# A change to a kernel

A Trainium2 kernel in raw Bass. Each change is traced through the code before it is run; then its result is given, and at the end why.

## The inputs

From the reference program:

~~~python
kernel_name = 'mk_adj_resnorm_d2_adj_r2_98bf58'
~~~

The reference program's inputs, by name, type and shape:

~~~text
x: float32 [4096, 128]
adj: float32 [4096, 4096]
L0_gnn_W: float32 [128, 128]
L0_gnn_attn_src: float32 [8, 16]
L0_gnn_attn_dst: float32 [8, 16]
L0_gnn_edge_W: float32 [8, 1]
L0_gnn_edge_b: float32 [8]
L0_gnn_fuse_W: float32 [128, 128]
L0_gnn_fuse_b: float32 [128]
L0_gnn_ln_g: float32 [128]
L0_gnn_ln_b: float32 [128]
L1_gnn_H_v: float32 [128, 1]
~~~

## The kernel

This version passes the check below. Lines that stand in the diff are not repeated here, as marked.

~~~python
from contextlib import ExitStack
import concourse.bass as bass
# ... lines 3 to 8 stand in the diff
RMAX = bass.bass_isa.ReduceOp.max
P = 128
N = 4096
F = 128
H = 8
D = F // H
HP = 32
HG = P // HP
NG = H // HG
NT = N // P
IB = 1024
NB = N // IB
HALF = 512
NH = IB // HALF
TB = IB // P
XW = 132
CH = 512
NC = N // CH
TC = CH // P
ALPHA = 0.2
# ... lines 29 to 68 stand in the diff
        d_max = sb("d_max", [P, H])
        d_top = sb("d_top", [P, H])
# ... lines 71 to 112 stand in the diff
        var_ready = sem("var_ready")
        std_ready = sem("std_ready")
# ... lines 115 to 129 stand in the diff
            sp.dma_start(w_sb[:, :], w).then_inc(consts_in, 16)
# ... lines 131 to 162 stand in the diff
                    pool.wait_ge(hid_mm, tt * 2 + q + 1)
                    nc.gpsimd.tensor_copy(xT_tile[:, q, :], xT_all[:, bass.ds(tt * 2 * P + q * P, P)]).then_inc(xT_tile_ready, 1)
            pool.wait_ge(d_max_ready, 1)
            nc.gpsimd.partition_all_reduce(d_top[:, :], d_max[:, :], P, RMAX).then_inc(d_top_ready, 1)
            pool.wait_ge(score_max_ready, 1)
            nc.gpsimd.partition_all_reduce(score_top[:, 1:2], score_top[:, 0:1], P, RMAX).then_inc(score_top_ready, 1)
# ... lines 169 to 276 stand in the diff
            for n in range(3):
                if n == 2:
# ... lines 279 to 373 stand in the diff
                return v.unsqueeze(2).to_broadcast([P, NT, F])
            def row(n):
                return rows_sb[:, n, :].unsqueeze(1).to_broadcast([P, NT, F])
            def normalise(dst, n):
                link(nc.vector.tensor_reduce(stat[:, 0, :], tiles(y_all), AX.X, ALU.add))
                link(nc.vector.tensor_scalar(stat[:, 0, :], stat[:, 0, :], 1.0 / F, None, ALU.mult))
                link(nc.vector.tensor_tensor(tiles(y_all), tiles(y_all), wide(stat[:, 0, :]), ALU.subtract))
                link(nc.vector.tensor_tensor(sq_all, y_all, y_all, ALU.mult))
                link(nc.vector.tensor_reduce(stat[:, 1, :], tiles(sq_all), AX.X, ALU.add))
# ... lines 383 to 395 stand in the diff
            nc.vector.tensor_reduce(score_top[:, 0:1], stat[:, 4, :], AX.X, ALU.max).then_inc(score_max_ready, 1)
# ... lines 397 to 424 stand in the diff
    import concourse.bacc as bacc
    from concourse import mybir as _mybir
    from concourse.bass_utils import run_bass_kernel_spmd
    x, adj, w, fuse_w = (np.asarray(a) for a in (x, adj, L0_gnn_W, L0_gnn_fuse_W))
    adj_t = adj.T.reshape(NT, P, NB, IB).transpose(2, 0, 1, 3).reshape(NB * NT * P, IB)
    attn = np.zeros((F, 2 * H), x.dtype)
    for h in range(H):
        attn[h * D:(h + 1) * D, h] = np.asarray(L0_gnn_attn_src)[h]
        attn[h * D:(h + 1) * D, H + h] = np.asarray(L0_gnn_attn_dst)[h]
    fuse = np.zeros((HG, HP, NG, F), x.dtype)
    fuse[:, 0:D] = fuse_w.T.reshape(NG, HG, D, F).transpose(1, 2, 0, 3)
    select = np.zeros((P, P), x.dtype)
    for c in range(HG):
# ... lines 438 to 445 stand in the diff
    args.append(nc.dram_tensor("out", x.shape, _mybir.dt.from_np(x.dtype), kind="ExternalOutput").ap())
    gnn_kernel(nc, *args)
    return run_bass_kernel_spmd(nc, [arrays], core_ids=[0]).results[0]["out"]
~~~

## The check

Each version is built for the chip and then run in the instruction-level simulator with its race detector on. The run must end, and the outputs must be finite and agree with the reference within bounds. A version can fail by a data race, a semaphore race, a deadlock, NaN or inf, wrong values, a read of memory that it has not written, or a refusal by the build. The simulator fills memory that was never written with NaN and refuses most reads of bytes that still belong to an earlier tile. The race detector takes semaphore waits and drains, with what follows from them, as order. Queue order serves between TensorE's matmuls and transposes, except in the row-tile case below; on another engine it does not order a compute instruction's write after an earlier compute instruction's read, whatever the distance. It also counts as data races, when nothing orders them, two engines on one PSUM bank and 32-partition quadrant, reads included; two matmuls from different row tiles of one tiling mode into one bank and quadrant; and two Pool instructions in which different Q7 cores both read or both write the same 16 partitions, the cores being counted from each operand's start partition. A wait on an engine's compute instruction covers its earlier compute instructions. Most reads of SBUF or PSUM bytes last written under another tensor's name are refused, padding included.

## Change 1, to the kernel above

~~~diff
--- before.py
+++ after.py
@@ -3,6 +3,7 @@
 from concourse import mybir
 F32 = mybir.dt.float32
 U32 = mybir.dt.uint32
+F32R = mybir.dt.float32r
 ALU = mybir.AluOpType
 ACT = mybir.ActivationFunctionType
 AX = mybir.AxisListType
@@ -29,40 +30,56 @@
 EPS = 1e-5
 NO_EDGE = -float(2.0 ** 100)
 W_MIN = 1e-25
-def gnn_kernel(nc, xT, x, adjT, wT, w, attn, edge, fuse, rows, select, out):
+QR = HP + H
+RING = 8
+ES = 4
+CONSTS = 10
+AGG0 = 2 * NG
+SC0 = 2
+def gnn_kernel(nc, xT, x, adjT, wT, w, attn, edge, edge_col, fuse, rows, select, pick, ident, out):
+    z_rows = nc.dram_tensor("z_rows", [H, N], F32, kind="Internal").ap()
+    z_inv_rows = nc.dram_tensor("z_inv_rows", [H, N], F32, kind="Internal").ap()
     with ExitStack() as ctx:
         def sb(name, shape, dt=F32):
             return ctx.enter_context(nc.sbuf_tensor(name, shape, dt))
         def sem(name):
             return ctx.enter_context(nc.semaphore(name))
         adj_in = sb("adj_in", [P, 2, IB])
-        no_edge = sb("no_edge", [P, IB])
-        signed = sb("signed", [P, 2, 2 * IB])
-        low = sb("low", [P, 2, IB])
+        pos = sb("pos", [P, IB])
+        hi = sb("hi", [P, 2, 2 * IB], F32R)
+        lo = sb("lo", [P, 2, IB], F32R)
+        fifth = sb("fifth", [P, NT * XW])
+        fifth_v = fifth[:, 0:4 * IB].rearrange("p (q n) -> p q n", q=2)
+        x1 = fifth[:, :].rearrange("p (t c) -> p t c", c=XW)
         big = sb("big", [P, 2 * H * IB])
         weights = big[:, :].rearrange("p (s h n) -> p s h n", s=2, h=H)
         xT_all = big[:, 0:N]
+        pick_in = big[:, N:N + H * P].rearrange("p (h n) -> p h n", h=H)
+        q_all = big[0:QR, 2 * N:3 * N]
         y_all = big[:, 0:N]
         sq_all = big[:, N:2 * N]
         x_all = big[:, 2 * N:3 * N]
         e_all = big[:, 3 * N:4 * N].rearrange("p (s n) -> p s n", s=4)
-        s_rows = sb("s_rows", [P, H * IB])
-        x1 = s_rows[:, 0:NT * XW].rearrange("p (t c) -> p t c", c=XW)
+        q_rows = sb("q_rows", [P, N], F32R)
         hid = sb("hid", [P, NT * F])
         agg = sb("agg", [P, NG, N])
-        xT_blk = sb("xT_blk", [P, IB])
+        ring = agg[:, :, :].rearrange("p g (s n) -> p (g s) n", n=IB)
         xT_tile = sb("xT_tile", [P, 2, P])
         h_tile = sb("h_tile", [P, 2, H, HP])
         proj = sb("proj", [P, F + H])
         w_sb = sb("w_sb", [P, F])
         attn_sb = sb("attn_sb", [P, 2 * H])
-        src_dst = sb("src_dst", [P, 2 * H])
+        src_cols = sb("src_cols", [P, QR])
         edge_sb = sb("edge_sb", [P, 2, H])
+        col_sb = sb("col_sb", [QR, 2])
+        col_w = sb("col_w", [QR, 3])
         w_abs = sb("w_abs", [P, H])
         w_inv = sb("w_inv", [P, H])
-        s_scale = sb("s_scale", [P, H])
-        s_bias = sb("s_bias", [P, H])
-        w_sign = sb("w_sign", [1, H], U32)
+        w_sign = sb("w_sign", [P, H], U32)
+        w_sgn = sb("w_sgn", [P, H])
+        signed_id = sb("signed_id", [P, H, P], F32R)
+        pick_sb = sb("pick_sb", [P, H, P], F32R)
+        ident_sb = sb("ident_sb", [P, P])
         d_all = sb("d_all", [P, NT * H])
         up_bias = sb("up_bias", [P, NT * H])
         exp_bias = sb("exp_bias", [P, NT * H])
@@ -71,42 +88,53 @@
         fuse_sb = sb("fuse_sb", [P, NG, F])
         rows_sb = sb("rows_sb", [P, 4, F])
         sel_sb = sb("sel_sb", [P, P])
-        z_inv = no_edge[:, :].rearrange("p (g n) -> p g n", g=NG)
-        agg_n = low[:, 0, :].rearrange("p (g n) -> p g n", g=NG)
+        z_sb = sb("z_sb", [P, H * N // P])
         z1_fix = sb("z1_fix", [P, TB])
+        agg_n = adj_in
         stat = sb("stat", [P, 8, NT])
         score_top = sb("score_top", [P, 2])
         ps = ctx.enter_context(nc.psum_tensor("ps", [P, 8, HALF], F32))
         acc = ps[:, 0:NG * NH, :].rearrange("p (g b) n -> p g b n", b=NH)
+        z_ps = ps[:, NG * NH:8, :].rearrange("p (s b) n -> p s b n", b=NH)
         consts_in = sem("consts_in")
         xT_in = sem("xT_in")
-        xT_blk_in = sem("xT_blk_in")
-        xT_blk_free = sem("xT_blk_free")
         x_in = sem("x_in")
-        adj_in_sem = [sem("adj_in_even"), sem("adj_in_odd")]
+        adj_arrived = [sem(f"adj_arrived_{q}") for q in range(2)]
         adj_free = sem("adj_free")
         src_dst_mm = sem("src_dst_mm")
         proj_ready = sem("proj_ready")
         xT_tile_ready = sem("xT_tile_ready")
         hid_mm = sem("hid_mm")
+        hid_copied = sem("hid_copied")
         hid_ready = sem("hid_ready")
+        heads_ready = sem("heads_ready")
+        q_mm = sem("q_mm")
+        q_scaled = sem("q_scaled")
+        q_ready = sem("q_ready")
         vec = sem("vec")
         d_max_ready = sem("d_max_ready")
         d_top_ready = sem("d_top_ready")
         setup_ready = sem("setup_ready")
-        s_mm = sem("s_mm")
-        s_ready = sem("s_ready")
         h_tile_ready = sem("h_tile_ready")
         no_edge_ready = sem("no_edge_ready")
         pos_ready = sem("pos_ready")
-        neg_ready = sem("neg_ready")
-        low_ready = sem("low_ready")
+        hi_ready = sem("hi_ready")
+        abs_ready = sem("abs_ready")
+        lo_ready = sem("lo_ready")
+        fifth_ready = sem("fifth_ready")
+        fifth_neg_ready = sem("fifth_neg_ready")
+        z_mm = sem("z_mm")
         score_ready = sem("score_ready")
         weight_ready = sem("weight_ready")
         agg_mm = sem("agg_mm")
         agg_ready = sem("agg_ready")
         zeroed = sem("zeroed")
-        z_mm = sem("z_mm")
+        z_out = sem("z_out")
+        z_in = sem("z_in")
+        z_inv_ready = sem("z_inv_ready")
+        z_inv_out = sem("z_inv_out")
+        z_inv_in = sem("z_inv_in")
+        spread_mm = sem("spread_mm")
         agg_n_ready = sem("agg_n_ready")
         y_mm = sem("y_mm")
         y_ready = sem("y_ready")
@@ -115,15 +143,16 @@
         score_max_ready = sem("score_max_ready")
         score_top_ready = sem("score_top_ready")
         x1_ready = sem("x1_ready")
+        ring_arrived = [sem(f"ring_arrived_{q}") for q in range(RING)]
+        ring_free = sem("ring_free")
         e_raw = sem("e_raw")
         e_ready = sem("e_ready")
         l1_mm = sem("l1_mm")
+        l1_z = sem("l1_z")
         l1_out = sem("l1_out")
+        out_ready = sem("out_ready")
         stored = sem("stored")
-        vec_out = sem("vec_out")
-        half_ready = sem("half_ready")
-        z_inv_ready = sem("z_inv_ready")
-        z1_ready = sem("z1_ready")
+        STEPS = NB * NT
         block = ctx.enter_context(nc.Block())
         @block.sync
         def _(sp):
@@ -131,32 +160,46 @@
             sp.dma_start(attn_sb[:, :], attn).then_inc(consts_in, 16)
             sp.dma_start(proj[:, 0:F], wT).then_inc(consts_in, 16)
             sp.dma_start(edge_sb[:, :, :], edge.partition_broadcast(P)).then_inc(consts_in, 16)
+            sp.dma_start(col_sb[:, :], edge_col).then_inc(consts_in, 16)
             sp.dma_start(fuse_sb[:, :, :], fuse).then_inc(consts_in, 16)
             sp.dma_start(rows_sb[:, :, :], rows.partition_broadcast(P)).then_inc(consts_in, 16)
             sp.dma_start(sel_sb[:, :], select).then_inc(consts_in, 16)
+            sp.dma_start(ident_sb[:, :], ident).then_inc(consts_in, 16)
+            sp.dma_start(pick_in, pick).then_inc(consts_in, 16)
             sp.dma_start(xT_all, xT).then_inc(xT_in, 16)
-            with sp.Fori(0, NB) as ib:
-                sp.wait_ge(xT_blk_free, ib + 1)
-                sp.dma_start(xT_blk[:, :], xT[:, bass.ds(ib * IB, IB)]).then_inc(xT_blk_in, 16)
-                with sp.Fori(0, NT // 2) as jj:
-                    for q in range(2):
-                        k = ib * NT + jj * 2 + q
-                        sp.wait_ge(adj_free, k + 1)
-                        sp.dma_start(adj_in[:, q, :], adjT[bass.ds(k * P, P), :]).then_inc(adj_in_sem[q], 16)
-            sp.wait_ge(agg_mm, 2 + NB * NT)
+            with sp.Fori(0, STEPS // 2) as kk:
+                for q in range(2):
+                    sp.wait_ge(adj_free, kk * 2 + q + 1)
+                    sp.dma_start(adj_in[:, q, :], adjT[bass.ds(kk * 2 * P + q * P, P), :]).then_inc(adj_arrived[q], 16)
+            sp.wait_ge(adj_free, STEPS + 1)
+            sp.dma_start(adj_in[:, 0, :], adjT[0:P, :]).then_inc(adj_arrived[0], 16)
+            sp.wait_ge(agg_mm, AGG0 + NG * STEPS)
             sp.dma_start(x_all.rearrange("p (t f) -> p t f", f=F), x.rearrange("(t p) f -> p t f", p=P)).then_inc(x_in, 16)
-            with sp.Fori(0, NB * NT // 2) as kk:
-                for q in range(2):
-                    sp.wait_ge(adj_free, NB * NT + kk * 2 + q + 1)
-                    sp.dma_start(adj_in[:, q, :], adjT[bass.ds(kk * 2 * P + q * P, P), :]).then_inc(adj_in_sem[q], 16)
-            sp.wait_ge(vec_out, 1)
-            sp.dma_start(out.rearrange("(t p) f -> p t f", p=P), y_all.rearrange("p (t f) -> p t f", f=F)).then_inc(stored, 16)
+            sp.wait_ge(agg_ready, 1 + NB * NG * NH)
+            for g in range(NG):
+                sp.dma_start(z_rows[g * HG:(g + 1) * HG, :], agg[D:P:HP, g, :]).then_inc(z_out, 16)
+            sp.wait_ge(z_out, NG * 16)
+            sp.dma_start(z_sb[:, :], z_rows.rearrange("h (a b) -> (h a) b", b=H * N // P)).then_inc(z_in, 16)
+            sp.wait_ge(z_inv_ready, 1)
+            sp.dma_start(z_inv_rows.rearrange("h (a b) -> (h a) b", b=H * N // P), z_sb[:, :]).then_inc(z_inv_out, 16)
+            sp.wait_ge(z_inv_out, 16)
+            for g in range(NG):
+                sp.dma_start(agg[D:P:HP, g, :], z_inv_rows[g * HG:(g + 1) * HG, :]).then_inc(z_inv_in, 16)
+            sp.wait_ge(y_ready, 1 + NC)
+            with sp.Fori(0, STEPS // RING) as kk:
+                for q in range(RING):
+                    sp.wait_ge(ring_free, kk * RING + q + 1)
+                    sp.dma_start(ring[:, q, :], adjT[bass.ds(kk * (RING * P) + q * P, P), :]).then_inc(ring_arrived[q], 16)
+            sp.wait_ge(out_ready, 1)
+            sp.dma_start(out.rearrange("(t p) f -> p t f", p=P), sq_all.rearrange("p (t f) -> p t f", f=F)).then_inc(stored, 16)
             sp.wait_ge(stored, 16)
         @block.gpsimd
         def _(pool):
             nc.gpsimd.memset(h_tile[:, :, :, :], 0.0).then_inc(zeroed, 1)
-            pool.wait_ge(zeroed, 1)
+            nc.gpsimd.memset(src_cols[:, :], 0.0).then_inc(zeroed, 1)
+            pool.wait_ge(zeroed, 2)
             nc.gpsimd.memset(h_tile[:, :, :, D:D + 1], 1.0).then_inc(zeroed, 1)
+            nc.gpsimd.memset(q_rows[:, :].bitcast(F32), 0.0).then_inc(zeroed, 1)
             pool.wait_ge(xT_in, 16)
             with pool.Fori(0, NT // 2) as tt:
                 for q in range(2):
@@ -169,108 +212,140 @@
         @block.tensor
         def _(pe):
             pe.sem_inc(hid_mm, 2)
-            pe.sem_inc(xT_blk_free, 1)
-            pe.sem_inc(agg_mm, 2)
-            pe.wait_ge(consts_in, 7 * 16)
+            pe.sem_inc(agg_mm, AGG0)
+            pe.sem_inc(z_mm, H)
+            pe.sem_inc(y_mm, 1)
+            pe.sem_inc(l1_mm, ES)
+            pe.wait_ge(consts_in, CONSTS * 16)
             nc.tensor.matmul(ps[:, 0, 0:2 * H], w_sb[:, :], attn_sb[:, :], start=True, stop=True).then_inc(src_dst_mm, 1)
-            pe.wait_ge(proj_ready, 2)
+            pe.wait_ge(proj_ready, 3)
             with pe.Fori(0, NT // 2) as tt:
                 for q in range(2):
                     pe.wait_ge(xT_tile_ready, tt * 2 + q + 1)
                     pe.wait_ge(hid_ready, tt * 2 + q + 1)
                     nc.tensor.matmul(ps[:, q, 0:F + H], xT_tile[:, q, :], proj[:, :], start=True, stop=True).then_inc(hid_mm, 1)
+            for c in range(N // HALF):
+                if c >= 4:
+                    pe.wait_ge(q_scaled, c - 3)
+                nc.tensor.matmul(ps[0:QR, 4 + c % 4, :], src_cols[:, :], xT_all[:, c * HALF:(c + 1) * HALF],
+                                 start=True, stop=True).then_inc(q_mm, 1)
+            sign = [pe.snap(nc.tensor.value_load(w_sign[0:1, h:h + 1], min_val=0, max_val=1) * IB) for h in range(H)]
             pe.wait_ge(hid_ready, NT + 2)
-            pe.wait_ge(zeroed, 2)
+            pe.wait_ge(zeroed, 3)
+            pe.wait_ge(q_ready, 3)
+            pe.wait_ge(setup_ready, 1)
             with pe.Fori(0, NB) as ib:
-                pe.wait_ge(xT_blk_in, ib * 16 + 16)
-                for n in range(H * NH):
-                    h, b = divmod(n, NH)
-                    pe.wait_ge(s_ready, ib * (H * NH) + n + 1)
-                    last = nc.tensor.matmul(ps[:, 4 + n % 4, :], src_dst[:, h:h + 1].to_broadcast([P, P]),
-                                            xT_blk[:, b * HALF:(b + 1) * HALF], start=True, stop=True)
-                    last.then_inc(s_mm, 1)
-                pe.wait_ge(s_mm, (ib + 1) * (H * NH))
-                pe.sem_inc(xT_blk_free, 1)
-                pe.wait_ge(agg_ready, ib * (NG * NH))
-                def step(k, q, start, stop):
+                def sums(k, q, h):
+                    s = h % 2
+                    if h == 0:
+                        pe.wait_ge(abs_ready, k + 1)
+                        pe.wait_ge(lo_ready, k + 1)
+                    pe.wait_ge(score_ready, k * H + h + 1)
+                    for b in range(NH):
+                        nc.tensor.matmul(z_ps[:, s, b, :], signed_id[:, h, :], hi[:, q, bass.ds(sign[h] + b * HALF, HALF)], start=True, stop=False)
+                        nc.tensor.matmul(z_ps[:, s, b, :], signed_id[:, h, :], lo[:, q, b * HALF:(b + 1) * HALF], start=False, stop=False)
+                    for b in range(NH):
+                        last = nc.tensor.matmul(z_ps[:, s, b, :], pick_sb[:, h, :], q_rows[:, bass.ds(ib * IB + b * HALF, HALF)], start=False, stop=True)
+                    last.then_inc(z_mm, 1)
+                def gather(k, q, g, start, stop):
                     pe.wait_ge(h_tile_ready, k + 1)
-                    for g in range(NG):
-                        pe.wait_ge(weight_ready, k * H + (g + 1) * HG)
-                        for b in range(NH):
-                            for c in range(HG):
-                                last = nc.tensor.matmul(acc[c * HP:(c + 1) * HP, g, b, :], h_tile[:, q, g * HG + c, :],
-                                                        weights[:, q, g * HG + c, b * HALF:(b + 1) * HALF],
-                                                        start=start, stop=stop)
+                    pe.wait_ge(weight_ready, k * H + (g + 1) * HG)
+                    for b in range(NH):
+                        for c in range(HG):
+                            last = nc.tensor.matmul(acc[c * HP:(c + 1) * HP, g, b, :], h_tile[:, q, g * HG + c, :],
+                                                    weights[:, q, g * HG + c, b * HALF:(b + 1) * HALF],
+                                                    start=start, stop=stop)
                     last.then_inc(agg_mm, 1)
-                step(ib * NT, 0, True, False)
-                step(ib * NT + 1, 1, False, False)
+                def step(k, q, start=False, stop=False, second=False):
+                    for h in range(H // 2):
+                        sums(k, q, h)
+                    if not start:
+                        gather(k - 1, 1 - q, 1, second, False)
+                    for h in range(H // 2, H):
+                        sums(k, q, h)
+                    if start:
+                        pe.wait_ge(agg_ready, 1 + ib * (NG * NH))
+                    gather(k, q, 0, start, stop)
+                    if stop:
+                        gather(k, q, 1, False, True)
+                step(ib * NT, 0, start=True)
+                step(ib * NT + 1, 1, second=True)
                 with pe.Fori(1, NT // 2 - 1) as jj:
                     for q in range(2):
-                        step(ib * NT + jj * 2 + q, q, False, False)
-                step(ib * NT + NT - 2, 0, False, False)
-                step(ib * NT + NT - 1, 1, False, True)
-            pe.wait_ge(agg_ready, NB * NG * NH)
+                        step(ib * NT + jj * 2 + q, q)
+                step(ib * NT + NT - 2, 0)
+                step(ib * NT + NT - 1, 1, stop=True)
+            pe.wait_ge(z_inv_in, NG * 16)
             with pe.Fori(0, NC) as c:
-                pe.wait_ge(agg_n_ready, c)
+                pe.wait_ge(agg_n_ready, c + 1)
                 for g in range(NG):
                     last = nc.tensor.matmul(ps[:, g, :], sel_sb[:, :], agg[:, g, bass.ds(c * CH, CH)], start=True, stop=True)
-                last.then_inc(z_mm, 1)
-                pe.wait_ge(agg_n_ready, c + 1)
-                pe.wait_ge(y_ready, c)
+                last.then_inc(spread_mm, 1)
+                pe.wait_ge(agg_n_ready, c + 2)
+                pe.wait_ge(y_ready, c + 1)
                 for t in range(TC):
                     for g in range(NG):
                         last = nc.tensor.matmul(ps[:, 4, t * F:(t + 1) * F], agg_n[:, g, t * P:(t + 1) * P],
                                                 fuse_sb[:, g, :], start=(g == 0), stop=(g == NG - 1))
                 last.then_inc(y_mm, 1)
             pe.wait_ge(x1_ready, 1)
-            pe.sem_inc(l1_mm, 4)
             with pe.Fori(0, NB) as ib:
-                pe.wait_ge(l1_out, ib * TB)
+                pe.wait_ge(l1_out, 1 + ib * TB)
                 def step1(k, jt, q, start, stop):
                     pe.wait_ge(e_ready, k + 1)
                     for t in range(TB):
-                        last = nc.tensor.matmul(ps[:, t, 0:F + 1], e_all[:, q, t * P:(t + 1) * P],
-                                                s_rows[:, bass.ds(jt * XW, F + 1)], start=start, stop=stop)
+                        last = nc.tensor.matmul(ps[:, t, 0:F + 1], e_all[:, q % ES, t * P:(t + 1) * P],
+                                                fifth[:, bass.ds(jt * XW, F + 1)], start=start, stop=stop)
                     last.then_inc(l1_mm, 1)
-                for q in range(4):
+                for q in range(ES):
                     step1(ib * NT + q, q, q, q == 0, False)
-                with pe.Fori(1, NT // 4 - 1) as jj:
-                    for q in range(4):
-                        step1(ib * NT + jj * 4 + q, jj * 4 + q, q, False, False)
-                for q in range(4):
-                    step1(ib * NT + NT - 4 + q, NT - 4 + q, q, False, q == 3)
+                with pe.Fori(1, NT // ES - 1) as jj:
+                    for q in range(ES):
+                        step1(ib * NT + jj * ES + q, jj * ES + q, q, False, False)
+                for q in range(ES):
+                    step1(ib * NT + NT - ES + q, NT - ES + q, q, False, q == ES - 1)
         @block.scalar
         def _(act):
             act.sem_inc(hid_ready, 2)
-            act.sem_inc(s_ready, 4)
+            act.sem_inc(agg_ready, 1)
             with act.Fori(0, NT // 2) as tt:
                 for q in range(2):
                     act.wait_ge(hid_mm, 2 + tt * 2 + q + 1)
-                    nc.scalar.copy(hid[:, bass.ds((tt * 2 + q) * F, F)], ps[:, q, 0:F]).then_inc(half_ready, 1)
-                    nc.scalar.copy(d_all[:, bass.ds((tt * 2 + q) * H, H)], ps[:, q, F:F + H]).then_inc(half_ready, 1)
-                    act.wait_ge(half_ready, (tt * 2 + q + 1) * 2)
+                    nc.scalar.copy(hid[:, bass.ds((tt * 2 + q) * F, F)], ps[:, q, 0:F]).then_inc(hid_copied, 1)
+                    nc.scalar.copy(d_all[:, bass.ds((tt * 2 + q) * H, H)], ps[:, q, F:F + H]).then_inc(hid_copied, 1)
+                    act.wait_ge(hid_copied, (tt * 2 + q + 1) * 2)
                     act.sem_inc(hid_ready, 1)
+            act.wait_ge(heads_ready, 1)
+            for c in range(N // HALF):
+                act.wait_ge(q_mm, c + 1)
+                nc.scalar.activation(q_all[:, c * HALF:(c + 1) * HALF], ps[0:QR, 4 + c % 4, :], ACT.Identity,
+                                     scale=col_w[:, 1:2], bias=col_w[:, 2:3]).then_inc(q_scaled, 1)
+            act.wait_ge(pos_ready, 2)
             act.wait_ge(setup_ready, 1)
-            act.wait_ge(zeroed, 2)
+            nc.scalar.copy(hi[:, 0, 0:IB], pos[:, :]).then_inc(hi_ready, 1)
+            nc.scalar.activation(hi[:, 0, IB:2 * IB], pos[:, :], ACT.Abs).then_inc(abs_ready, 1)
+            nc.scalar.mul(fifth_v[:, 0, 0:IB], pos[:, :], ALPHA).then_inc(fifth_ready, 1)
+            act.wait_ge(zeroed, 3)
             with act.Fori(0, NB) as ib:
-                for n in range(H * NH):
-                    h, b = divmod(n, NH)
-                    if b == 0:
-                        act.wait_ge(low_ready, ib * (NT * H) + h + 1)
-                    act.wait_ge(s_mm, ib * (H * NH) + n + 1)
-                    nc.scalar.activation(s_rows[:, h * IB + b * HALF:h * IB + (b + 1) * HALF], ps[:, 4 + n % 4, :],
-                                         ACT.Identity, scale=s_scale[:, h:h + 1], bias=s_bias[:, h:h + 1]).then_inc(s_ready, 1)
                 with act.Fori(0, NT // 2) as jj:
                     for q in range(2):
                         k = ib * NT + jj * 2 + q
                         jt = jj * 2 + q
-                        act.wait_ge(agg_mm, k + 1)
+                        act.wait_ge(agg_mm, k * NG + NG)
                         nc.scalar.copy(h_tile[:, q, :, 0:D], hid[:, bass.ds(jt * F, F)].rearrange("p (h d) -> p h d", h=H)).then_inc(h_tile_ready, 1)
                         for h in range(H):
-                            act.wait_ge(score_ready, k * H + h + 1)
+                            act.wait_ge(score_ready, SC0 + k * H + h + 1)
                             nc.scalar.activation(weights[:, q, h, :], weights[:, q, h, :], ACT.Exp,
                                                  scale=w_abs[:, h:h + 1], bias=exp_bias[:, bass.ds(jt * H + h, 1)]).then_inc(weight_ready, 1)
-                act.wait_ge(agg_mm, 2 + ib * NT + NT)
+                            if h == 2:
+                                act.wait_ge(pos_ready, k + 3)
+                                act.wait_ge(z_mm, k * H + H)
+                                nc.scalar.copy(hi[:, 1 - q, 0:IB], pos[:, :]).then_inc(hi_ready, 1)
+                            if h == 3:
+                                nc.scalar.activation(hi[:, 1 - q, IB:2 * IB], pos[:, :], ACT.Abs).then_inc(abs_ready, 1)
+                            if h == 4:
+                                nc.scalar.mul(fifth_v[:, 1 - q, 0:IB], pos[:, :], ALPHA).then_inc(fifth_ready, 1)
+                act.wait_ge(agg_mm, AGG0 + ib * (NG * NT) + NG * NT)
                 for g in range(NG):
                     for b in range(NH):
                         nc.scalar.copy(agg[:, g, bass.ds(ib * IB + b * HALF, HALF)], acc[:, g, b, :]).then_inc(agg_ready, 1)
@@ -279,95 +354,118 @@
                     act.wait_ge(score_top_ready, 1)
                     act.wait_ge(x1_ready, 1)
                     with act.Fori(0, NB) as ib:
-                        with act.Fori(0, NT // 4) as jj:
-                            for q in range(4):
-                                jt = jj * 4 + q
+                        with act.Fori(0, NT // RING) as jj:
+                            for q in range(RING):
+                                jt = jj * RING + q
                                 k = ib * NT + jt
                                 act.wait_ge(l1_mm, k + 1)
-                                act.wait_ge(adj_in_sem[q % 2], 16 * (NB * NT // 2) + ib * (16 * NT // 2) + jj * 32 + 16 * (q // 2) + 16)
-                                nc.scalar.activation(e_all[:, q, :], adj_in[:, q % 2, :], ACT.Exp,
+                                act.wait_ge(ring_arrived[q], ib * (16 * NT // RING) + jj * 16 + 16)
+                                nc.scalar.activation(e_all[:, q % ES, :], ring[:, q, :], ACT.Exp,
                                                      scale=stat[:, 4, bass.ds(jt, 1)], bias=stat[:, 5, 0:1]).then_inc(e_raw, 1)
                 act.wait_ge(var_ready, n + 1)
                 nc.scalar.sqrt(stat[:, 3, :], stat[:, 2, :]).then_inc(std_ready, 1)
         @block.vector
         def _(dve):
             chain = [0]
+            def tick(ins):
+                chain[0] += 1
+                return ins.then_inc(vec, 1)
             def link(ins):
-                chain[0] += 1
-                ins.then_inc(vec, 1)
+                tick(ins)
                 dve.wait_ge(vec, chain[0])
-            dve.sem_inc(low_ready, H)
             dve.sem_inc(adj_free, 2)
-            dve.wait_ge(consts_in, 7 * 16)
+            dve.sem_inc(pos_ready, 1)
+            dve.sem_inc(score_ready, SC0)
+            dve.sem_inc(agg_n_ready, 1)
+            dve.sem_inc(y_ready, 1)
+            dve.sem_inc(ring_free, RING)
+            dve.sem_inc(l1_out, 1)
+            dve.wait_ge(consts_in, CONSTS * 16)
+            dve.wait_ge(zeroed, 2)
             dve.wait_ge(src_dst_mm, 1)
-            nc.vector.tensor_copy(src_dst[:, :], ps[:, 0, 0:2 * H]).then_inc(proj_ready, 1)
             nc.vector.tensor_copy(proj[:, F:F + H], ps[:, 0, H:2 * H]).then_inc(proj_ready, 1)
-            nc.vector.tensor_scalar(w_sign[0:1, :], edge_sb[0:1, 0, :].bitcast(U32), 31, None, ALU.logical_shift_right).then_inc(vec, 1)
-            chain[0] += 1
-            link(nc.vector.tensor_scalar(w_abs[:, :].bitcast(U32), edge_sb[:, 0, :].bitcast(U32), 0x7FFFFFFF, None, ALU.bitwise_and))
-            link(nc.vector.tensor_scalar(w_abs[:, :], w_abs[:, :], W_MIN, None, ALU.max))
-            link(nc.vector.reciprocal(w_inv[:, :], w_abs[:, :]))
-            link(nc.vector.tensor_scalar(s_scale[:, :], w_inv[:, :], ALPHA - 1.0, None, ALU.mult))
-            link(nc.vector.tensor_tensor(s_bias[:, :], edge_sb[:, 1, :], s_scale[:, :], ALU.mult))
-            sign = [nc.vector.value_load(w_sign[0:1, h:h + 1], min_val=0, max_val=1) for h in range(H)]
-            sign = [dve.snap(s * IB) for s in sign]
+            nc.vector.tensor_copy(src_cols[:, 0:H], ps[:, 0, 0:H]).then_inc(proj_ready, 1)
+            nc.vector.tensor_copy(src_cols[:, HP:HP + H], ps[:, 0, 0:H]).then_inc(proj_ready, 1)
+            tick(nc.vector.tensor_scalar(col_w[:, 0:1].bitcast(U32), col_sb[:, 0:1].bitcast(U32), 0x7FFFFFFF, None, ALU.bitwise_and))
+            tick(nc.vector.tensor_scalar(w_abs[:, :].bitcast(U32), edge_sb[:, 0, :].bitcast(U32), 0x7FFFFFFF, None, ALU.bitwise_and))
+            link(nc.vector.tensor_scalar(w_sign[:, :], edge_sb[:, 0, :].bitcast(U32), 31, None, ALU.logical_shift_right))
+            tick(nc.vector.tensor_scalar(col_w[:, 0:1], col_w[:, 0:1], W_MIN, None, ALU.max))
+            tick(nc.vector.tensor_scalar(w_abs[:, :], w_abs[:, :], W_MIN, None, ALU.max))
+            link(nc.vector.tensor_copy(w_sgn[:, :], w_sign[:, :]))
+            tick(nc.vector.reciprocal(col_w[:, 1:2], col_w[:, 0:1]))
+            tick(nc.vector.reciprocal(w_inv[:, :], w_abs[:, :]))
+            link(nc.vector.tensor_scalar(w_sgn[:, :], w_sgn[:, :], -2.0, 1.0, ALU.mult, ALU.add))
+            link(nc.vector.tensor_scalar(col_w[:, 1:2], col_w[:, 1:2], 1.0 - ALPHA, None, ALU.mult))
+            nc.vector.tensor_tensor(col_w[:, 2:3], col_sb[:, 1:2], col_w[:, 1:2], ALU.mult).then_inc(heads_ready, 1)
+            for h in range(H):
+                tick(nc.vector.tensor_scalar(signed_id[:, h, :], ident_sb[:, :], w_sgn[:, h:h + 1], None, ALU.mult))
+            link(nc.vector.tensor_copy(pick_sb[:, :, :], pick_in))
+            sign = [dve.snap(nc.vector.value_load(w_sign[0:1, h:h + 1], min_val=0, max_val=1) * IB) for h in range(H)]
+            dve.wait_ge(q_scaled, N // HALF)
+            dve.wait_ge(zeroed, 4)
+            nc.vector.tensor_copy(q_rows[0:QR, :], q_all).then_inc(q_ready, 1)
+            dve.wait_ge(q_ready, 1)
+            nc.vector.tensor_tensor(q_rows[HP:QR, :], q_all[HP:QR, :], q_rows[HP:QR, :].bitcast(F32), ALU.subtract).then_inc(q_ready, 2)
             dve.wait_ge(hid_ready, NT + 2)
             nc.vector.tensor_reduce(d_max[:, :], d_all[:, :].rearrange("p (t h) -> p h t", h=H), AX.X, ALU.max).then_inc(d_max_ready, 1)
             d_v = d_all[:, :].rearrange("p (t h) -> p t h", h=H)
-            nc.vector.scalar_tensor_tensor(out=up_bias[:, :].rearrange("p (t h) -> p t h", h=H), in0=d_v, scalar=1.0 - ALPHA,
-                                           in1=w_inv[:, :].unsqueeze(1).to_broadcast([P, NT, H]), op0=ALU.mult, op1=ALU.mult).then_inc(vec, 1)
-            chain[0] += 1
+            tick(nc.vector.scalar_tensor_tensor(out=up_bias[:, :].rearrange("p (t h) -> p t h", h=H), in0=d_v, scalar=1.0 - ALPHA,
+                                                in1=w_inv[:, :].unsqueeze(1).to_broadcast([P, NT, H]), op0=ALU.mult, op1=ALU.mult))
             dve.wait_ge(d_top_ready, 1)
             link(nc.vector.scalar_tensor_tensor(out=exp_bias[:, :].rearrange("p (t h) -> p t h", h=H), in0=d_v, scalar=ALPHA,
                                                 in1=d_top[:, :].unsqueeze(1).to_broadcast([P, NT, H]), op0=ALU.mult, op1=ALU.subtract))
             dve.sem_inc(setup_ready, 1)
+            def masked(k, q):
+                nc.vector.tensor_scalar(pos[:, :], adj_in[:, q, :], 0.0, NO_EDGE, ALU.is_le, ALU.mult).then_inc(no_edge_ready, 1)
+                dve.wait_ge(no_edge_ready, k + 1)
+                nc.vector.tensor_tensor(pos[:, :], adj_in[:, q, :], pos[:, :], ALU.add).then_inc(pos_ready, 1)
+                dve.wait_ge(pos_ready, k + 2)
+                dve.sem_inc(adj_free, 1)
+            def rest(k, q):
+                dve.wait_ge(hi_ready, k + 1)
+                nc.vector.tensor_tensor(lo[:, q, :], pos[:, :], hi[:, q, 0:IB].bitcast(F32), ALU.subtract).then_inc(lo_ready, 1)
+            def negative(k, q):
+                dve.wait_ge(fifth_ready, k + 1)
+                nc.vector.tensor_scalar(fifth_v[:, q, IB:2 * IB].bitcast(U32), fifth_v[:, q, 0:IB].bitcast(U32),
+                                        0x80000000, None, ALU.bitwise_or).then_inc(fifth_neg_ready, 1)
+            dve.wait_ge(adj_arrived[0], 16)
+            masked(0, 0)
+            rest(0, 0)
+            negative(0, 0)
             with dve.Fori(0, NB) as ib:
                 with dve.Fori(0, NT // 2) as jj:
                     for q in range(2):
                         jt = jj * 2 + q
                         k = ib * NT + jt
-                        dve.wait_ge(adj_in_sem[q], ib * (8 * NT) + jj * 16 + 16)
-                        dve.wait_ge(pos_ready, k)
-                        nc.vector.tensor_scalar(no_edge[:, :], adj_in[:, q, :], 0.0, NO_EDGE, ALU.is_le, ALU.mult).then_inc(no_edge_ready, 1)
-                        dve.wait_ge(no_edge_ready, k + 1)
-                        dve.wait_ge(score_ready, k * H)
-                        nc.vector.tensor_tensor(signed[:, q, 0:IB], adj_in[:, q, :], no_edge[:, :], ALU.add).then_inc(pos_ready, 1)
-                        dve.wait_ge(pos_ready, k + 1)
-                        dve.sem_inc(adj_free, 1)
-                        nc.vector.tensor_scalar(signed[:, q, IB:2 * IB].bitcast(U32), signed[:, q, 0:IB].bitcast(U32),
-                                                0x80000000, None, ALU.bitwise_or).then_inc(neg_ready, 1)
-                        dve.wait_ge(neg_ready, k + 1)
-                        def lower(h):
-                            if q == 0:
-                                dve.wait_ge(s_ready, 4 + ib * (H * NH) + (h + 1) * NH)
-                            dve.wait_ge(score_ready, k * H + h - 1) if h >= 1 else None
-                            nc.vector.scalar_tensor_tensor(out=low[:, h % 2, :], in0=signed[:, q, bass.ds(sign[h], IB)], scalar=ALPHA,
-                                                           in1=s_rows[:, h * IB:(h + 1) * IB], op0=ALU.mult, op1=ALU.add).then_inc(low_ready, 1)
-                        def upper(h):
+                        dve.wait_ge(fifth_neg_ready, k + 1)
+                        for h in range(H):
                             if h % HG == 0:
-                                dve.wait_ge(agg_mm, k + 1)
-                            dve.wait_ge(low_ready, H + k * H + h + 1)
-                            nc.vector.scalar_tensor_tensor(out=weights[:, q, h, :], in0=signed[:, q, bass.ds(sign[h], IB)],
-                                                           scalar=up_bias[:, bass.ds(jt * H + h, 1)], in1=low[:, h % 2, :],
+                                dve.wait_ge(agg_mm, k * NG + h // HG + 1)
+                            dve.wait_ge(z_mm, H + k * H + h + 1)
+                            nc.vector.scalar_tensor_tensor(out=weights[:, q, h, :], in0=z_ps[:, h % 2, :, :].rearrange("p b n -> p (b n)"),
+                                                           scalar=up_bias[:, bass.ds(jt * H + h, 1)],
+                                                           in1=fifth_v[:, q, bass.ds(sign[h], IB)],
                                                            op0=ALU.add, op1=ALU.max).then_inc(score_ready, 1)
-                        lower(0)
-                        for h in range(H):
-                            if h + 1 < H:
-                                lower(h + 1)
-                            upper(h)
-            dve.wait_ge(agg_mm, 2 + NB * NT)
+                            if h == 0:
+                                dve.wait_ge(adj_arrived[1 - q], ib * (8 * NT) + jj * 16 + 16 * (1 + q))
+                                dve.wait_ge(abs_ready, k + 1)
+                                dve.wait_ge(lo_ready, k + 1)
+                                masked(k + 1, 1 - q)
+                            if h == 5:
+                                rest(k + 1, 1 - q)
+                            if h == 7:
+                                negative(k + 1, 1 - q)
+            dve.wait_ge(z_in, 16)
+            nc.vector.reciprocal(z_sb[:, :], z_sb[:, :]).then_inc(z_inv_ready, 1)
             with dve.Fori(0, NC) as c:
-                dve.wait_ge(z_mm, c + 1)
-                dve.wait_ge(agg_n_ready, c)
-                nc.vector.reciprocal(z_inv, ps[:, 0:NG, :]).then_inc(z_inv_ready, 1)
-                dve.wait_ge(z_inv_ready, c + 1)
-                dve.wait_ge(y_mm, c)
-                nc.vector.tensor_tensor(agg_n, agg[:, :, bass.ds(c * CH, CH)], z_inv, ALU.mult).then_inc(agg_n_ready, 1)
+                dve.wait_ge(spread_mm, c + 1)
                 dve.wait_ge(y_mm, c + 1)
+                nc.vector.tensor_tensor(agg_n[:, :, 0:CH], agg[:, :, bass.ds(c * CH, CH)], ps[:, 0:NG, :], ALU.mult).then_inc(agg_n_ready, 1)
+                dve.wait_ge(y_mm, c + 2)
                 nc.vector.tensor_tensor(y_all[:, bass.ds(c * CH, CH)].rearrange("p (t f) -> p t f", f=F),
                                         ps[:, 4, :].rearrange("p (t f) -> p t f", f=F),
                                         rows_sb[:, 0, :].unsqueeze(1).to_broadcast([P, TC, F]), ALU.add).then_inc(y_ready, 1)
-            dve.wait_ge(y_ready, NC)
+            dve.wait_ge(y_ready, 1 + NC)
             def tiles(v):
                 return v.rearrange("p (t f) -> p t f", f=F)
             def wide(v):
@@ -383,13 +481,13 @@
                 nc.vector.tensor_scalar(stat[:, 2, :], stat[:, 1, :], 1.0 / F, EPS, ALU.mult, ALU.add).then_inc(var_ready, 1)
                 dve.wait_ge(std_ready, n)
                 link(nc.vector.reciprocal(stat[:, 6, :], stat[:, 3, :]))
-                link(nc.vector.tensor_tensor(dst, tiles(y_all), wide(stat[:, 6, :]), ALU.mult))
-            normalise(tiles(y_all), 1)
+                return nc.vector.tensor_tensor(dst, tiles(y_all), wide(stat[:, 6, :]), ALU.mult)
+            link(normalise(tiles(y_all), 1))
             link(nc.vector.tensor_tensor(tiles(y_all), tiles(y_all), row(1), ALU.mult))
             link(nc.vector.tensor_tensor(tiles(y_all), tiles(y_all), row(2), ALU.add))
             dve.wait_ge(x_in, 16)
             link(nc.vector.scalar_tensor_tensor(out=y_all, in0=y_all, scalar=0.0, in1=x_all, op0=ALU.max, op1=ALU.add))
-            normalise(x1[:, :, 0:F], 2)
+            link(normalise(x1[:, :, 0:F], 2))
             link(nc.vector.memset(x1[:, :, F:F + 1], 1.0))
             link(nc.vector.tensor_tensor(tiles(sq_all), x1[:, :, 0:F], row(3), ALU.mult))
             link(nc.vector.tensor_reduce(stat[:, 4, :], tiles(sq_all), AX.X, ALU.add))
@@ -397,28 +495,27 @@
             dve.wait_ge(score_top_ready, 1)
             nc.vector.tensor_scalar(stat[:, 5, 0:1], score_top[:, 1:2], 0.0, -1.0, ALU.max, ALU.mult).then_inc(x1_ready, 1)
             with dve.Fori(0, NB) as ib:
-                with dve.Fori(0, NT // 4) as jj:
-                    for q in range(4):
-                        k = ib * NT + jj * 4 + q
+                with dve.Fori(0, NT // RING) as jj:
+                    for q in range(RING):
+                        k = ib * NT + jj * RING + q
                         dve.wait_ge(e_raw, k + 1)
-                        nc.vector.scalar_tensor_tensor(out=e_all[:, q, :], in0=adj_in[:, q % 2, :], scalar=0.0, in1=e_all[:, q, :],
+                        nc.vector.scalar_tensor_tensor(out=e_all[:, q % ES, :], in0=ring[:, q, :], scalar=0.0, in1=e_all[:, q % ES, :],
                                                        op0=ALU.not_equal, op1=ALU.mult).then_inc(e_ready, 1)
                         dve.wait_ge(e_ready, k + 1)
-                        dve.sem_inc(adj_free, 1)
-                dve.wait_ge(l1_mm, 4 + ib * NT + NT)
+                        dve.sem_inc(ring_free, 1)
+                dve.wait_ge(l1_mm, ES + ib * NT + NT)
                 z1 = ps[:, :, F:F + 1].rearrange("p t o -> p (t o)")
-                nc.vector.tensor_scalar(z1_fix[:, :], z1, 0.0, None, ALU.is_equal).then_inc(z1_ready, 1)
-                dve.wait_ge(z1_ready, ib * 3 + 1)
-                nc.vector.tensor_tensor(z1_fix[:, :], z1_fix[:, :], z1, ALU.add).then_inc(z1_ready, 1)
-                dve.wait_ge(z1_ready, ib * 3 + 2)
-                nc.vector.reciprocal(z1_fix[:, :], z1_fix[:, :]).then_inc(z1_ready, 1)
-                dve.wait_ge(z1_ready, ib * 3 + 3)
+                nc.vector.tensor_scalar(z1_fix[:, :], z1, 0.0, None, ALU.is_equal).then_inc(l1_z, 1)
+                dve.wait_ge(l1_z, ib * 3 + 1)
+                nc.vector.tensor_tensor(z1_fix[:, :], z1_fix[:, :], z1, ALU.add).then_inc(l1_z, 1)
+                dve.wait_ge(l1_z, ib * 3 + 2)
+                nc.vector.reciprocal(z1_fix[:, :], z1_fix[:, :]).then_inc(l1_z, 1)
+                dve.wait_ge(l1_z, ib * 3 + 3)
                 for t in range(TB):
                     nc.vector.scalar_tensor_tensor(out=y_all[:, bass.ds(ib * IB + t * F, F)], in0=ps[:, t, 0:F], scalar=z1_fix[:, t:t + 1],
-                                                   in1=s_rows[:, bass.ds(ib * (TB * XW) + t * XW, F)], op0=ALU.mult, op1=ALU.add).then_inc(l1_out, 1)
-            dve.wait_ge(l1_out, NB * TB)
-            normalise(tiles(sq_all), 3)
-            nc.vector.tensor_copy(y_all, sq_all).then_inc(vec_out, 1)
+                                                   in1=fifth[:, bass.ds(ib * (TB * XW) + t * XW, F)], op0=ALU.mult, op1=ALU.add).then_inc(l1_out, 1)
+            dve.wait_ge(l1_out, 1 + NB * TB)
+            normalise(tiles(sq_all), 3).then_inc(out_ready, 1)
 def kernel(x, adj, L0_gnn_W, L0_gnn_attn_src, L0_gnn_attn_dst, L0_gnn_edge_W, L0_gnn_edge_b, L0_gnn_fuse_W,
            L0_gnn_fuse_b, L0_gnn_ln_g, L0_gnn_ln_b, L1_gnn_H_v):
     import numpy as np
@@ -438,8 +535,14 @@
         select[c * HP + D, c * HP:(c + 1) * HP] = 1.0
     rows = np.stack([np.asarray(a).reshape(F) for a in (L0_gnn_fuse_b, L0_gnn_ln_g, L0_gnn_ln_b, L1_gnn_H_v)])
     edge = np.stack([np.asarray(L0_gnn_edge_W).reshape(H), np.asarray(L0_gnn_edge_b).reshape(H)])
-    arrays = {"xT": x.T, "x": x, "adjT": adj_t, "wT": w.T, "w": w, "attn": attn, "edge": edge,
-              "fuse": fuse.reshape(P, NG, F), "rows": rows, "select": select}
+    edge_col = np.zeros((HP + H, 2), x.dtype)
+    edge_col[0:H] = edge_col[HP:HP + H] = edge.T
+    pick = np.zeros((P, H, P), x.dtype)
+    for h in range(H):
+        pick[h, h] = pick[HP + h, h] = 1.0
+    arrays = {"xT": x.T, "x": x, "adjT": adj_t, "wT": w.T, "w": w, "attn": attn, "edge": edge, "edge_col": edge_col,
+              "fuse": fuse.reshape(P, NG, F), "rows": rows, "select": select,
+              "pick": pick, "ident": np.eye(P, dtype=x.dtype)}
     arrays = {n: np.ascontiguousarray(a) for n, a in arrays.items()}
     nc = bacc.Bacc("TRN2", target_bir_lowering=False, num_devices=1)
     args = [nc.dram_tensor(n, a.shape, _mybir.dt.from_np(a.dtype), kind="ExternalInput").ap() for n, a in arrays.items()]
~~~

### Trace

1. Hunks in order.
 - Constants: F32R, QR=40, RING=8, ES=4, CONSTS=10, AGG0=4, SC0=2.
 - Buffers: `pos`, `hi`, `lo`, `fifth` (aliased as `x1`), `q_rows`, `signed_id`, `pick_sb` and `z_sb` are new. `q_all` and `pick_in` lie in `big`, `ring` in `agg`, and `agg_n` in `adj_in`. `z_ps` takes banks 4-7.
 - SP: one flat adjacency loop plus one extra load, a DRAM round trip for z, an eight-slot ring, and a store from `sq_all`.
 - Pool: two more memsets.
 - PE: q matmuls, F32R `sums`, split `gather`, spread.
 - ACT: q scaling, `hi`, abs and fifth copies.
 - DVE: setup, `masked`/`rest`/`negative`, scores from PSUM, and the tail.
 - Host: `edge_col`, `pick`, `ident`.

2. Space. In KiB: adj_in 8, pos 4, hi 16, lo 8, fifth 16.5, big 64, q_rows 16, hid 16 and agg 32 make 180.5. xT_tile, h_tile, proj and w_sb add about 4. signed_id and pick_sb add 8, ident 0.5, the d/bias arrays 3, fuse, rows and sel 3.5, z_sb and stat 2, and scraps about 0.5. The total is about 202, below roughly 208. `fifth_v` needs 4096 of 4224 elements.

3. Setup counts. The `consts_in` loads are w, attn, wT, edge, edge_col, fuse, rows, select, ident and pick: ten, as CONSTS says. `proj_ready` gets three increments and PE waits for 3. `zeroed` reaches 2 after `src_cols`, 3 after the ones column and 4 after `q_rows`; its waits use 2, 3 and 4 accordingly. The argument order matches the signature.

4. Does PE read `w_sign` before DVE writes it? `value_load` follows the q matmuls. At c=7 PE waits `q_scaled` 4, ACT scales only after `heads_ready`, and DVE raises that after the `link` covering `w_sign`. Ordered.

5. q path. Matmul c uses bank 4+c%4 and waits `q_scaled` c-3 from c=4, so bank 4 is drained first. xT reaches PE through `xT_tile_ready`. Rows 8..31 of `src_cols` and `edge_col` are zero, giving 0*8e24+0=0. DVE copies 40 rows to F32R, waits `q_ready` 1, then subtracts on rows 32..39, which hold the same q as rows 0..7. `pick` adds rows h and 32+h, giving high plus residual. Rows 40..127 are zero from Pool and DVE waits `zeroed` 4.

6. `.then_inc(q_ready, 2)` is a compute increment of 2. The Trainium skill's overview says compute semaphores increment by 1, so this is a doubt. The count is coherent at 1+2=3 against `wait_ge(q_ready, 3)`, and no printed line shows a builder refusal. It stays a small risk, like the F32 memset of an F32R operand, whose contents are zero anyway.

7. Values. The new score is max(z + up_bias, α·signed), with z = signed + (1-α)(s+b)/|w|. It equals leaky(x) minus α(s+b+d), scaled by 1/|w|. exp_bias restores αd, and α(s+b) is constant per destination and cancels in normalisation. For sign 1, -|hi| - lo equals -pos on an edge; off an edge pos is -2^100, lo is 0 and the result is -2^100. `fifth` supplies αpos or -α|pos|. Consistent.

8. Score loop, `z_ps`. PE `sums` waits score_ready k*8+h+1. With SC0=2 that means the score two heads earlier is read, the last user of slot h%2. DVE waits z_mm 8+8k+h+1. For k=0,h=0 these are 1 (met by the seed) and 9. For k=127,h=7 they are 1024 and 1032. PE and DVE thus use different bank pairs.

9. Gather order is (0,0),(0,1),(1,0)..., index 2k+g, across blocks too because `stop` issues g=1 at once. DVE waits agg_mm 2k+g+1, with seed 4, which is completion of gather(k-2,g). ACT waits 2k+2 before `h_tile`, hence gather(k-2,1). The start flags are step 0 for g=0 and, through `second`, step 1 for step 0's g=1. Accumulator banks 0-3 are rewritten only after agg_ready 1+4ib.

10. `pos`, `hi`, `lo` and `fifth` reuse. `masked(k+1)` overwrites `pos` after abs_ready k+1 and lo_ready k+1; the fifth copy's read is covered by fifth_neg_ready k+1. ACT writes hi[1-q] after z_mm 8k+8, so all sums of k-1 are done. DVE writes lo[1-q] after head 5's z_mm. ACT writes fifth[1-q] after a score of step k, which covers step k-1's reads; `negative` follows via fifth_ready. PE waits abs_ready and lo_ready, and abs follows the hi copy on ACT. No gap shows.

11. Deadlock? In step k, PE at head 4 first needs weight_ready for k-1. ACT finishes k-1 using pos_ready k+2, given at DVE head 0 of k-1. DVE `rest(k+1)` after head 5 needs ACT's head-2 copy, which needs only score 2. DVE `negative` needs ACT's head 4, already scored. ACT at step k needs gather(k-2,1), issued in step k-1 at the latest. No cycle. At k=127 the lookahead reads adj_arrived[0] 768+240+32=1040=65·16, and SP issues load 65 after adj_free 129=2+127, so it arrives.

12. z round trip. Agg rows 16,48,80,112 go to DRAM and SP waits 32. The 8×4096 values become 128×256, `z_in` leads to the reciprocal, and the write-back waits 16. PE waits z_inv_in 32. Row D of `agg_n` then holds 1/z squared rather than 1. The `fuse` row there is zero, so only z under about 1e-19 would produce inf·0, which ordinary scores do not approach. DMA dim 0 steps whole rows, the allowed dimension.

13. Tail. Spread c waits agg_n_ready c+1, the mult waits y_mm c+1, and bank 4 waits y_ready c+1, all seeded with 1. `ring` loads overwrite `agg` after y_ready 9, which follows the last DVE read of `agg`. ring_arrived[q] is 64ib+16jj+16, right for NT/8=4 trips. e slots q%4 wait l1_mm k+1 with seed 4. `x1` overwrites `fifth` after chained vec waits that cover `negative(128)`. The final `normalise` squares into sq_all, links its reduction, then writes sq_all; `out_ready` guards the store.

14. Weighing. No ordering, count or value fault was found. The riskiest new access is ACT's rewrite of `hi[:, 1 - q]` beside PE's matmuls, closed by `act.wait_ge(z_mm, k * H + H)`. What remains is a possible builder objection to the increment of 2 or to F32R producers. The forecast is a pass.

Verdict before the run: it passes the check (chance of passing: 79 in 100).

### Result

The version passed the check.

## Why change 1 passed

A near version read memory that it had not written, or went out of bounds:

~~~text
RuntimeError: Attempt to read data for sbuf tensor q_rows (id: 12) accessed memory that's partially uninitialized
~~~

From that version to this one:

~~~diff
--- before.py
+++ after.py
@@ -200,4 +200,5 @@
             pool.wait_ge(zeroed, 2)
             nc.gpsimd.memset(h_tile[:, :, :, D:D + 1], 1.0).then_inc(zeroed, 1)
+            nc.gpsimd.memset(q_rows[:, :].bitcast(F32), 0.0).then_inc(zeroed, 1)
             pool.wait_ge(xT_in, 16)
             with pool.Fori(0, NT // 2) as tt:
@@ -402,4 +403,5 @@
             sign = [dve.snap(nc.vector.value_load(w_sign[0:1, h:h + 1], min_val=0, max_val=1) * IB) for h in range(H)]
             dve.wait_ge(q_scaled, N // HALF)
+            dve.wait_ge(zeroed, 4)
             nc.vector.tensor_copy(q_rows[0:QR, :], q_all).then_inc(q_ready, 1)
             dve.wait_ge(q_ready, 1)
~~~

The easiest break is in the matmul that adds the source term. `pick_sb[:, h, :]` against `q_rows[:, bass.ds(ib * IB + b * HALF, HALF)]` streams all 128 partitions, but DVE's copy fills only `q_rows[0:QR, :]`, which is 40 rows. The zeros in `pick_sb` do not excuse rows 40 to 127: a matmul reads them all, and NaN times 0 is NaN.

What keeps it right is `nc.gpsimd.memset(q_rows[:, :].bitcast(F32), 0.0)`, the fourth increment of `zeroed`. `dve.wait_ge(zeroed, 4)` orders the memset before the copy over the same 40 rows. PE starts `sums` only after `pe.wait_ge(q_ready, 3)`, which follows that wait, so the zeros and both DVE writes are in place.

The near version lacks exactly those two lines. Its message names `q_rows` as "partially uninitialized". It prints no instruction; the `pick_sb` matmul is the likely reader, since the printed DVE reads stay inside the 40 written rows.

The rule that never-written memory may as a rule not be read comes from the check's text and the message.

The other close point, ACT's rewrite of `hi[:, 1 - q]`, is held by `act.wait_ge(z_mm, k * H + H)`: with a seed of 8, all sums of step k-1 are complete.

The trace in hindsight. The forecast was right. Step 5 decided it: it followed `q_rows` to "Rows 40..127 are zero from Pool" and named the wait `zeroed` 4. Step 14 ranked the `hi` rewrite as riskiest, although the near run failed on `q_rows`.

Step 11 is false in "which needs only score 2". The copy after head 2 also waits `pos_ready` k+3, supplied by `masked(k + 1, 1 - q)` after DVE's head 0, and `z_mm` 8k+8, the sums through step k-1. Both come earlier than DVE's wait for the copy, so no cycle results. Step 5 also misnames an axis: `src_cols` is `[P, QR]`, so its zeros are in columns 8 to 31, which become rows 8 to 31 of the product; only `edge_col` has them as rows.

The pass settles step 6's doubt for this build and simulator: `.then_inc(q_ready, 2)` and the F32 memset of an F32R tensor were accepted. Behaviour on a chip was not run.

To carry over. When a new matmul operand spans all 128 partitions but its producer writes fewer, find who fills the remaining rows under that tensor's name, and the wait that orders the fill before the partial write and the matmul. Zeros in the other operand do not make unwritten rows safe.
